# A change to a kernel

A Trainium2 kernel in Tile for eight cores. Each change is traced through the code before it is run; then its result is given, and at the end why.

## The inputs

From the reference program:

~~~python
kernel_name = 'mk_prb_d1_jaxref_r4_d8c6cd'
~~~

The reference program's inputs, by name, type and shape, before any split over the cores:

~~~text
L0_attn_x: bfloat16 [8, 1024, 256]
L0_attn_in_proj_w: bfloat16 [1160, 256]
L0_attn_conv_w: bfloat16 [640, 4]
L0_attn_conv_b: bfloat16 [640]
L0_attn_dt_bias: bfloat16 [8]
L0_attn_lambda_base: bfloat16 [8, 32]
L0_attn_theta_base: bfloat16 [8, 32]
L0_attn_theta_w1: bfloat16 [256, 48]
L0_attn_theta_w2: bfloat16 [48, 256]
L0_attn_viscosity_eta: bfloat16 [8, 32]
L0_attn_D: bfloat16 [8]
L0_attn_norm_w: bfloat16 [512]
L0_attn_out_proj_w: bfloat16 [256, 512]
L0_ffn_router_w: bfloat16 [256, 8]
L0_ffn_router_b: bfloat16 [8]
L0_ffn_expert_w: bfloat16 [8, 256, 256]
L0_ffn_expert_b: bfloat16 [8, 256]
~~~

## The kernel

This version passes the check below. Lines that stand in the diff are not repeated here, as marked.

~~~python
from contextlib import ExitStack
import concourse.tile as tile
from concourse import mybir
BF = mybir.dt.bfloat16
F32 = mybir.dt.float32
ACT = mybir.ActivationFunctionType
ALU = mybir.AluOpType
AX = mybir.AxisListType
PI = 3.14159265
TWO_PI = 6.283185
INV_2PI = 1.0 / 6.283185307179586
MAGIC = 12582912.0
LIM = 85.0
CORES = ("core_a", "core_b", "hbm")
def input_shard_spec():
    return {"L0_attn_x": (CORES, None, None)}
def bc(ap, axis, n):
    u = ap.unsqueeze(axis)
    shape = list(u.shape)
    shape[axis] = n
    return u.to_broadcast(shape)
def kernel(tc, ins, outs):
    nc = tc.nc
    out = outs[0]
    V, S, G, T, Y = nc.vector, nc.scalar, nc.gpsimd, nc.tensor, nc.sync
    x_d = ins["L0_attn_x"]
    win_d = ins["L0_attn_in_proj_w"]
    cw_d = ins["L0_attn_conv_w"]
    cb_d = ins["L0_attn_conv_b"]
# ... lines 30 to 35 stand in the diff
        wpa = early.enter_context(tc.sbuf_pool(name="worka", bufs=2))
        pp = es.enter_context(tc.psum_pool(name="ps", bufs=8))
        dp = es.enter_context(tc.tile_pool(name="dram", bufs=1, space=tile.bass.MemoryType.DRAM))
        es.enter_context(nc.allow_non_contiguous_dma(reason="small parameter loads"))
        es.enter_context(nc.allow_low_precision(reason="bf16 operands"))
        def C(name, shape, dt=BF):
            return cp.tile(shape, dt, name=name)
        def A(name, shape, dt=BF, tag=None):
            return ap_.tile(shape, dt, name=name, tag=tag or name)
        def ps(shape, dt=F32):
            full = pp.tile([128, 512] if dt == F32 else [128, 1024], dt, name="psb", tag="psb")
            n = 1
            for s in shape[1:]:
                n *= s
            ap = full[: shape[0], :n]
            if len(shape) == 3:
                ap = ap.rearrange("p (a b) -> p a b", a=shape[1])
            elif len(shape) == 4:
                ap = ap.rearrange("p (a b c) -> p a b c", a=shape[1], b=shape[2])
# ... lines 55 to 138 stand in the diff
                V.bn_stats(st[:, n], x_sb[:, n])
# ... lines 140 to 152 stand in the diff
                    T.transpose(p0[:, kk, n * 128 : n * 128 + 128], x_sb[:, 4 * hf + n, kk * 128 : kk * 128 + 128], ident[:])
            S.copy(xT[:, :, 512 * hf : 512 * hf + 512], p0)
        wdtT = A("wdtT", [128, 2, 8])
# ... lines 156 to 176 stand in the diff
        V.tensor_copy(dhl[:, 0], dtf)
        V.tensor_tensor(dhl[:, 1], dtf, dhl[:, 0], ALU.subtract)
        pdt = ps([128, 128], BF)
        T.transpose(pdt, dhl[:].rearrange("p a b -> p (a b)"), ident[:])
        dtT = A("dtT", [128, 128])
# ... lines 182 to 247 stand in the diff
        def bcproj(hf):
            sl = slice(512 * hf, 512 * hf + 512)
            p = ps([128, 512])
            for i, (k, kk) in enumerate([(k, kk) for k in range(4) for kk in range(2)]):
                T.matmul(p, wbT[:, kk, k], xnT[:, kk, 1 + k + 512 * hf : 513 + k + 512 * hf], start=i == 0, stop=i == 7)
            S.activation(bcs[:, sl], p, ACT.Silu, bias=cbbc[:])
# ... lines 254 to 290 stand in the diff
            for kk in range(2):
# ... lines 292 to 303 stand in the diff
                T.matmul(p, wzxT[:, kk, i * 512 + c * 128 : i * 512 + c * 128 + 128], xnT[:, kk, 4 + 512 * hf : 516 + 512 * hf], start=kk == 0, stop=kk == 1)
            return p
        def xproj(hf):
            for c in range(4):
                S.copy(xin[:, c, 4 + 512 * hf : 516 + 512 * hf], proj(1, hf, c))
        def zproj(hf):
            for c in range(4):
                S.activation(zs[:, c, 512 * hf : 512 * hf + 512], proj(0, hf, c), ACT.Silu)
        def conv(n):
            p = ps([128, 512])
            T.matmul(p, ones[0:1, :], cbx[:], start=True, stop=False, skip_group_check=True)
# ... lines 315 to 363 stand in the diff
            for e in range(8):
# ... lines 365 to 394 stand in the diff
            for dd in range(2):
                T.transpose(p[:, c, dd * 128 : dd * 128 + 128], wo[:, dd, c * 128 : c * 128 + 128], ident[:])
        for c in range(4):
            V.tensor_scalar(woT[:, c], p[:, c], nw[:, c : c + 1], None, ALU.mult)
# ... lines 399 to 477 stand in the diff
~~~

## The check

Each version is built for the chip and then run in the instruction-level simulator with its race detector on. The run must end, and the outputs must be finite and agree with the reference within bounds. A version can fail by a data race, a semaphore race, a deadlock, NaN or inf, wrong values, a read of memory that it has not written, or a refusal by the build. The simulator fills memory that was never written with NaN and refuses most reads of bytes that still belong to an earlier tile. Tile gives a tile its slot at its first write; tiles of one tag take their slots in the order in which the code first writes them, while other ready work may be reordered; a deadlock over slots is found when the kernel is built. The race detector takes semaphore waits and drains, with what follows from them, as order. Queue order serves between TensorE's matmuls and transposes, except in the row-tile case below; on another engine it does not order a compute instruction's write after an earlier compute instruction's read, whatever the distance. It also counts as data races, when nothing orders them, two engines on one PSUM bank and 32-partition quadrant, reads included; two matmuls from different row tiles of one tiling mode into one bank and quadrant; and two Pool instructions in which different Q7 cores both read or both write the same 16 partitions, the cores being counted from each operand's start partition. A wait on an engine's compute instruction covers its earlier compute instructions. Most reads of SBUF or PSUM bytes last written under another tensor's name are refused, padding included.

## Change 1, to the kernel above

~~~diff
--- before.py
+++ after.py
@@ -30,6 +30,8 @@
     with ExitStack() as es:
         cp = es.enter_context(tc.sbuf_pool(name="const", bufs=1))
         wpc = es.enter_context(tc.sbuf_pool(name="workc", bufs=2))
+        xpool = es.enter_context(tc.sbuf_pool(name="xpool", bufs=2))
+        es.enter_context(tc.manual_schedule())
         early = ExitStack()
         es.callback(early.close)
         ap_ = early.enter_context(tc.sbuf_pool(name="early", bufs=1))
@@ -55,84 +57,79 @@
             return ap
         x_sb = C("x_sb", [128, 8, 256])
         xv = x_d[0].rearrange("(n p) d -> p n d", p=128)
+        xn = A("xn", [128, 8, 256], tag="xn_dg")
+        xT = A("xT", [128, 2, 1024], tag="xT_wzxT")
+        t1a = A("t1a", [49, 1024])
+        wbk = A("wbk", [128, 4, 256], tag="wbk_bcs")
+        wbT = A("wbT", [128, 2, 4, 128], tag="wbT_wo")
+        wzx = A("wzx", [128, 8, 256])
+        xin = A("xin", [128, 4, 1028])
+        wdt = A("wdt", [8, 256])
+        w1 = A("w1", [128, 2, 48])
+        w2a = A("w2a", [49, 256])
+        wbc = A("wbc", [128, 256])
+        cwall = A("cwall", [128, 5, 4])
+        etlb = A("etlb", [128, 2, 2])
+        cbbc = A("cbbc", [128, 1])
+        dtb = A("dtb", [128, 8])
+        rw = A("rw", [128, 2, 8])
+        rbb = A("rbb", [128, 8])
+        db = A("db", [128, 8])
+        cbx = A("cbx", [1, 512])
+        nw = A("nw", [128, 4])
+        ew = C("ew", [128, 2, 8, 256])
+        eb = C("eb", [8, 256])
+        ident = C("ident", [128, 128])
+        ones = C("ones", [128, 128])
+        negh = C("negh", [128, 8], F32)
+        mask = C("mask", [128, 128])
+        dmat = C("dmat", [128, 2, 2, 2, 128])
+        ud = C("ud", [128, 2, 2, 2, 1024])
+        S.preload_act_table_set("natural_log_exp_and_others")
         Y.dma_start(x_sb[:, 0:4], xv[:, 0:4])
         S.dma_start(x_sb[:, 4:8], xv[:, 4:8])
-        wdt = A("wdt", [8, 256])
         Y.dma_start(wdt[:], win_d[1152:1160])
-        dtb = A("dtb", [128, 8])
-        G.dma_start(dtb[:], ins["L0_attn_dt_bias"][:].partition_broadcast(128))
-        rw = A("rw", [128, 2, 8])
+        S.dma_start(cwall[:], cw_d.rearrange("(c p) k -> p c k", p=128))
+        Y.dma_start(wbc[:], win_d[1024:1152])
+        Y.dma_start(w1[:], ins["L0_attn_theta_w1"].rearrange("(c p) e -> p c e", p=128))
         S.dma_start(rw[:], ins["L0_ffn_router_w"].rearrange("(c p) e -> p c e", p=128))
-        w1 = A("w1", [128, 2, 48])
-        Y.dma_start(w1[:], ins["L0_attn_theta_w1"].rearrange("(c p) e -> p c e", p=128))
-        w2a = A("w2a", [49, 256])
         Y.dma_start(w2a[:48], ins["L0_attn_theta_w2"][:, :])
         S.dma_start(w2a[48:49], ins["L0_attn_theta_base"].rearrange("h k -> (h k)").unsqueeze(0))
-        wbc = A("wbc", [128, 256])
-        Y.dma_start(wbc[:], win_d[1024:1152])
-        cwall = A("cwall", [128, 5, 4])
-        S.dma_start(cwall[:], cw_d.rearrange("(c p) k -> p c k", p=128))
-        etlb = A("etlb", [128, 2, 2])
-        G.dma_start(etlb[:, 0], ins["L0_attn_viscosity_eta"].rearrange("(c j) k -> (j k) c", j=4))
-        G.dma_start(etlb[:, 1], ins["L0_attn_lambda_base"].rearrange("(c j) k -> (j k) c", j=4))
-        cbbc = A("cbbc", [128, 1])
+        S.dma_start(etlb[:, 0], ins["L0_attn_viscosity_eta"].rearrange("(c j) k -> (j k) c", j=4))
+        S.dma_start(etlb[:, 1], ins["L0_attn_lambda_base"].rearrange("(c j) k -> (j k) c", j=4))
+        Y.dma_start(wzx[:, 4:8], win_d[512:1024].rearrange("(c p) d -> p c d", p=128))
+        Y.dma_start(cbx[:], cb_d[0:512].unsqueeze(0))
+        Y.dma_start(wzx[:, 0:4], win_d[0:512].rearrange("(c p) d -> p c d", p=128))
+        for kk in range(2):
+            Y.dma_start(ew[:, kk], ins["L0_ffn_expert_w"][:, kk * 128 : kk * 128 + 128].rearrange("e p d -> p e d"))
+        Y.dma_start(eb[:], ins["L0_ffn_expert_b"][:, :])
+        Y.dma_start(nw[:], ins["L0_attn_norm_w"].rearrange("(c p) -> p c", p=128))
+        G.memset(negh[:], -0.5)
+        G.memset(ident[:], 1.0)
+        G.affine_select(ident[:], ident[:], [[-1, 128]], ALU.is_equal, 0.0, base=0, channel_multiplier=1)
+        G.dma_start(dtb[:], ins["L0_attn_dt_bias"][:].partition_broadcast(128))
+        G.dma_start(rbb[:], ins["L0_ffn_router_b"][:].partition_broadcast(128))
+        G.dma_start(db[:], ins["L0_attn_D"][:].partition_broadcast(128))
         for g in range(2):
             for r in range(2):
                 q = g * 2 + r
                 G.dma_start(cbbc[32 * q : 32 * q + 32], cb_d[512 + 64 * g : 576 + 64 * g].rearrange("(k r) -> k r", r=2)[:, r : r + 1])
-        rbb = A("rbb", [128, 8])
-        G.dma_start(rbb[:], ins["L0_ffn_router_b"][:].partition_broadcast(128))
-        db = A("db", [128, 8])
-        G.dma_start(db[:], ins["L0_attn_D"][:].partition_broadcast(128))
-        wzx = A("wzx", [128, 8, 256])
-        Y.dma_start(wzx[:, 4:8], win_d[512:1024].rearrange("(c p) d -> p c d", p=128))
-        cbx = A("cbx", [1, 512])
-        Y.dma_start(cbx[:], cb_d[0:512].unsqueeze(0))
-        ew = C("ew", [128, 2, 8, 256])
-        for kk in range(2):
-            Y.dma_start(ew[:, kk], ins["L0_ffn_expert_w"][:, kk * 128 : kk * 128 + 128].rearrange("e p d -> p e d"))
-        eb = C("eb", [8, 256])
-        Y.dma_start(eb[:], ins["L0_ffn_expert_b"][:, :])
-        Y.dma_start(wzx[:, 0:4], win_d[0:512].rearrange("(c p) d -> p c d", p=128))
-        wo = A("wo", [128, 2, 512])
-        Y.dma_start(wo[:], ins["L0_attn_out_proj_w"].rearrange("(c p) e -> p c e", p=128))
-        nw = A("nw", [128, 4])
-        Y.dma_start(nw[:], ins["L0_attn_norm_w"].rearrange("(c p) -> p c", p=128))
-        ident = C("ident", [128, 128])
-        V.memset(ident[:], 1.0)
-        G.affine_select(ident[:], ident[:], [[-1, 128]], ALU.is_equal, 0.0, base=0, channel_multiplier=1)
-        ones = C("ones", [128, 128])
         V.memset(ones[:], 1.0)
-        negh = C("negh", [128, 8], F32)
-        V.memset(negh[:], -0.5)
         one8 = A("one8", [128, 8], F32)
         V.memset(one8[:], 1.0)
-        on512 = A("on512", [128, 512])
-        V.memset(on512[:], 1.0)
         lim = A("lim", [128, 128])
         V.memset(lim[:], LIM)
         hpi = A("hpi", [128, 1], F32)
         V.memset(hpi[:], PI / 2)
         wei = A("wei", [128, 8], F32)
-        G.iota(wei[:], [[-1, 8]], base=8, channel_multiplier=0, allow_small_or_imprecise_dtypes=True)
-        sel = A("sel", [128, 8, 2, 4, 32])
-        selb = wpa.tile([128, 8, 2, 4, 32], BF, name="selb", tag="xe")
-        V.memset(sel[:], 1.0)
-        V.memset(selb[:], 1.0)
-        pat = [[-8, 8], [-4, 2], [-1, 4], [0, 32]]
-        G.affine_select(sel[:], sel[:], pat, ALU.is_equal, 0.0, base=0, channel_multiplier=1)
-        G.affine_select(selb[:], selb[:], pat, ALU.is_equal, 0.0, base=-64, channel_multiplier=1)
-        V.tensor_tensor(sel[:], sel[:], selb[:], ALU.add)
-        mask = C("mask", [128, 128])
-        V.memset(mask[:], 1.0)
-        G.affine_select(mask[:], mask[:], [[1, 128]], ALU.is_ge, 0.0, base=0, channel_multiplier=-1)
+        xnT = C("xnT", [128, 2, 1028])
+        V.memset(xnT[:, :, 0:4], 0.0)
+        V.memset(xin[:, :, 0:4], 0.0)
+        id2 = A("id2", [128, 64])
+        sel = A("sel", [128, 64, 32])
         st = A("st", [128, 8, 6], F32)
         mv = A("mv", [128, 8, 2], F32)
         rstd = A("rstd", [128, 8], F32)
-        xn = A("xn", [128, 8, 256], tag="xn_dg")
-        xT = A("xT", [128, 2, 1024], tag="xT_wzxT")
-        xnT = C("xnT", [128, 2, 1028])
-        V.memset(xnT[:, :, 0:4], 0.0)
         for hf in range(2):
             sl = slice(4 * hf, 4 * hf + 4)
             for n in range(4 * hf, 4 * hf + 4):
@@ -140,13 +137,11 @@
                 V.bn_aggr(mv[:, n], st[:, n])
             V.tensor_scalar(rstd[:, sl], mv[:, sl, 1], 1e-5, None, ALU.add)
             G.tensor_tensor(rstd[:, sl], rstd[:, sl], negh[:, 0:4], ALU.pow)
+        V.tensor_tensor(id2[:], ident[:, 0:64], ident[:, 64:128], ALU.add)
+        S.copy(sel[:], bc(id2[:], 2, 32))
+        for hf in range(2):
             for n in range(4 * hf, 4 * hf + 4):
                 V.tensor_scalar(xn[:, n], x_sb[:, n], mv[:, n, 0:1], rstd[:, n : n + 1], ALU.subtract, ALU.mult)
-            p1 = ps([128, 2, 512], BF)
-            for kk in range(2):
-                for n in range(4):
-                    T.transpose(p1[:, kk, n * 128 : n * 128 + 128], xn[:, 4 * hf + n, kk * 128 : kk * 128 + 128], ident[:])
-            V.tensor_copy(xnT[:, :, 4 + 512 * hf : 516 + 512 * hf], p1)
             p0 = ps([128, 2, 512], BF)
             for kk in range(2):
                 for n in range(4):
@@ -156,21 +151,46 @@
         pw = ps([128, 2, 8], BF)
         for kk in range(2):
             T.transpose(pw[:, kk], wdt[:, kk * 128 : kk * 128 + 128], ident[:8, :8])
-        V.tensor_copy(wdtT[:], pw)
+        for hf in range(2):
+            p1 = ps([128, 2, 512], BF)
+            for kk in range(2):
+                for n in range(4):
+                    T.transpose(p1[:, kk, n * 128 : n * 128 + 128], xn[:, 4 * hf + n, kk * 128 : kk * 128 + 128], ident[:])
+            V.tensor_copy(xnT[:, :, 4 + 512 * hf : 516 + 512 * hf], p1)
+            if hf == 0:
+                V.tensor_copy(wdtT[:], pw)
+        G.iota(wei[:], [[-1, 8]], base=8, channel_multiplier=0, allow_small_or_imprecise_dtypes=True)
+        G.memset(t1a[:], 1.0)
+        G.memset(mask[:], 1.0)
+        G.affine_select(mask[:], mask[:], [[1, 128]], ALU.is_ge, 0.0, base=0, channel_multiplier=-1)
         pr = ps([128, 8, 16])
         for n in range(8):
             for kk in range(2):
                 T.matmul(pr[:, n, 8:16], xnT[:, kk, 4 + n * 128 : 132 + n * 128], wdtT[:, kk], start=kk == 0, stop=kk == 1)
-        for n in range(8):
-            for kk in range(2):
-                T.matmul(pr[:, n, 0:8], xT[:, kk, n * 128 : n * 128 + 128], rw[:, kk], start=kk == 0, stop=kk == 1)
+        pt1 = []
+        for hf in range(2):
+            p = ps([48, 512])
+            for kk in range(2):
+                T.matmul(p, w1[:, kk], xnT[:, kk, 4 + 512 * hf : 516 + 512 * hf], start=kk == 0, stop=kk == 1)
+            pt1.append(p)
         da = A("da", [128, 8, 8], F32)
         dab = A("dab", [128, 8, 8], F32)
-        dt = C("dt", [128, 8, 8], F32)
+        dt = A("dt", [128, 8, 8], F32)
         V.tensor_tensor(da[:], pr[:, :, 8:16], bc(dtb[:], 1, 8), ALU.add)
         V.scalar_tensor_tensor(dab[:], da[:], -1.0, da[:], ALU.mult, ALU.max)
         S.activation(dab[:], dab[:], ACT.Exp, scale=-1.0)
         S.activation(dab[:], dab[:], ACT.Ln, bias=one8[:, 0:1])
+        S.preload_act_table_set("silu_and_others")
+        for hf in range(2):
+            S.activation(t1a[:48, 512 * hf : 512 * hf + 512], pt1[hf], ACT.Tanh)
+        for n in range(8):
+            for kk in range(2):
+                T.matmul(pr[:, n, 0:8], xT[:, kk, n * 128 : n * 128 + 128], rw[:, kk], start=kk == 0, stop=kk == 1)
+        pcs = ps([128, 8])
+        for kk in range(2):
+            T.matmul(pcs, ones[:], rw[:, kk], start=kk == 0, stop=kk == 1)
+        for k in range(4):
+            V.tensor_scalar(wbk[:, k], wbc[:], cwall[:, 4, k : k + 1], None, ALU.mult)
         V.scalar_tensor_tensor(dt[:], da[:], 0.0, dab[:], ALU.max, ALU.add)
         dhl = A("dhl", [128, 2, 64])
         dtf = dt[:].rearrange("p n h -> p (n h)")
@@ -182,66 +202,98 @@
         V.tensor_copy(dtT[:], pdt)
         etl = A("etl", [128, 2, 2], F32)
         V.tensor_copy(etl[:], etlb[:])
-        t1a = A("t1a", [49, 1024])
-        V.memset(t1a[:], 1.0)
-        for hf in range(2):
-            p = ps([48, 512])
-            for kk in range(2):
-                T.matmul(p, w1[:, kk], xnT[:, kk, 4 + 512 * hf : 516 + 512 * hf], start=kk == 0, stop=kk == 1)
-            S.activation(t1a[:48, 512 * hf : 512 * hf + 512], p, ACT.Tanh)
+        pwb = ps([128, 2, 4, 128], BF)
+        for kk in range(2):
+            for k in range(4):
+                T.transpose(pwb[:, kk, k], wbk[:, k, kk * 128 : kk * 128 + 128], ident[:])
+        lg = A("lg", [128, 8, 8], F32)
+        l2 = A("l2", [128, 8, 8], F32)
+        l3 = A("l3", [128, 8, 8], F32)
+        lm = A("lm", [128, 8], F32)
+        gate = A("gate", [128, 8], F32)
+        oh = A("oh", [128, 8, 8])
+        cs = A("cs", [128, 8], F32)
+        ohT = C("ohT", [8, 1024])
+        ohd = dp.tile([8, 8, 128], BF, name="ohd")
+        def router1():
+            V.tensor_copy(cs[:], pcs)
+            V.tensor_tensor(l2[:], bc(cs[:], 1, 8), bc(mv[:, :, 0], 2, 8), ALU.mult)
+            V.tensor_tensor(lg[:], pr[:, :, 0:8], l2[:], ALU.subtract)
+            V.tensor_tensor(lg[:], lg[:], bc(rstd[:], 2, 8), ALU.mult)
+            V.tensor_tensor(lg[:], lg[:], bc(rbb[:], 1, 8), ALU.add)
+            V.tensor_reduce(lm[:], lg[:], AX.X, ALU.max)
+            V.tensor_tensor(lg[:], lg[:], bc(lm[:], 2, 8), ALU.subtract)
+            V.scalar_tensor_tensor(l3[:], lg[:], 0.0, bc(wei[:], 1, 8), ALU.is_ge, ALU.mult)
+            V.tensor_reduce(lm[:], l3[:], AX.X, ALU.max)
+            V.tensor_tensor(l3[:], l3[:], bc(lm[:], 2, 8), ALU.is_equal)
+        def router2():
+            V.tensor_reduce(gate[:], l2[:], AX.X, ALU.add)
+            V.reciprocal(gate[:], gate[:])
+            V.tensor_tensor(oh[:], l3[:], bc(gate[:], 2, 8), ALU.mult)
+            poh = ps([8, 1024], BF)
+            for n in range(8):
+                T.transpose(poh[:, n * 128 : n * 128 + 128], oh[:, n], ident[:])
+            V.tensor_copy(ohT[:], poh)
+            Y.dma_start(ohd[:].rearrange("n e t -> e n t"), ohT[:].rearrange("e (n t) -> e n t", n=8))
         eu = A("eu", [128, 2, 1024])
         ev = A("ev", [128, 2, 1024])
         co = A("co", [128, 2, 1024])
         si = A("si", [128, 2, 1024])
         ldt = A("ldt", [128, 2, 1024], F32)
         plast = A("plast", [128, 2], F32)
-        def theta(hf):
+        FD = C("FD", [128, 2, 8], F32)
+        class Th:
+            pass
+        def theta_a(hf):
+            ths = []
             for h in range(2):
+                th = Th()
                 sl = slice(512 * hf, 512 * hf + 512)
-                p = ps([128, 512])
-                T.matmul(p, w2a[:, h * 128 : h * 128 + 128], t1a[:, sl], start=True, stop=True)
+                th.p = ps([128, 512])
+                T.matmul(th.p, w2a[:, h * 128 : h * 128 + 128], t1a[:, sl], start=True, stop=True)
                 q = ps([128, 4, 128])
                 for n in range(4):
-                    T.matmul(q[:, n], sel[:, 4 * hf + n, h].rearrange("p j k -> p (j k)"), dtT[:], start=True, stop=True)
-                q = q.rearrange("p n t -> p (n t)")
-                thc = wpa.tile([128, 512], F32, name="thc", tag="thc")
-                thd = wpa.tile([128, 512], F32, name="thd", tag="thd")
-                V.tensor_scalar(thc[:], p, PI / 2, -PI / 2, ALU.min, ALU.max)
-                S.activation(ldt[:, h, sl], thc[:], ACT.Square)
-                V.scalar_tensor_tensor(thd[:], thc[:], INV_2PI, q, ALU.mult, ALU.mult)
-                ph = wpa.tile([128, 512], F32, name="ph", tag="ph")
+                    i = 8 * (4 * hf + n) + 4 * h
+                    T.matmul(q[:, n], sel[:, i : i + 4].rearrange("p j k -> p (j k)"), dtT[:], start=True, stop=True)
+                th.q = q.rearrange("p n t -> p (n t)")
+                th.dtr = wpa.tile([128, 512], F32, name="dtr", tag="dtr", bufs=4)
+                th.thc = wpa.tile([128, 512], F32, name="thc", tag="thc")
+                th.thd = wpa.tile([128, 512], F32, name="thd", tag="thd")
+                th.ph = th.thc
+                V.tensor_scalar(th.thc[:], th.p, PI / 2, -PI / 2, ALU.min, ALU.max)
+                S.activation(ldt[:, h, sl], th.thc[:], ACT.Square)
+                S.copy(th.dtr[:], th.q)
+                G.tensor_scalar(ldt[:, h, sl], ldt[:, h, sl], etl[:, 0, h : h + 1], etl[:, 1, h : h + 1], ALU.mult, ALU.add)
+                G.tensor_tensor(ldt[:, h, sl], ldt[:, h, sl], th.dtr[:], ALU.mult)
+                V.scalar_tensor_tensor(th.thd[:], th.thc[:], INV_2PI, th.q, ALU.mult, ALU.mult)
+                ths.append(th)
+            for h in range(2):
+                th = ths[h]
                 init = 0.0 if hf == 0 else plast[:, h : h + 1]
-                V.tensor_tensor_scan(ph[:], on512[:], thd[:], init, ALU.mult, ALU.add)
+                V.tensor_tensor_scan(th.ph[:], bc(one8[:, 0], 1, 512), th.thd[:], init, ALU.mult, ALU.add)
                 if hf == 0:
-                    V.tensor_copy(plast[:, h : h + 1], ph[:, 511:512])
-                G.tensor_scalar(ldt[:, h, sl], ldt[:, h, sl], etl[:, 0, h : h + 1], etl[:, 1, h : h + 1], ALU.mult, ALU.add)
-                V.tensor_tensor(ldt[:, h, sl], ldt[:, h, sl], q, ALU.mult)
+                    V.tensor_copy(plast[:, h : h + 1], th.ph[:, 511:512])
+                V.tensor_scalar(th.thd[:], th.ph[:], MAGIC, MAGIC, ALU.add, ALU.subtract)
+                G.tensor_tensor(th.ph[:], th.ph[:], th.thd[:], ALU.subtract)
                 for n in range(4):
                     tl = slice(512 * hf + 128 * n, 512 * hf + 128 * n + 128)
                     V.tensor_tensor_scan(ldt[:, h, tl], ldt[:, h, tl], lim[:], 0.0, ALU.add, ALU.min)
-                V.tensor_scalar(thd[:], ph[:], MAGIC, MAGIC, ALU.add, ALU.subtract)
-                V.tensor_tensor(ph[:], ph[:], thd[:], ALU.subtract)
-                S.activation(si[:, h, sl], ph[:], ACT.Sin, scale=TWO_PI)
-                S.activation(thd[:], ph[:], ACT.Abs)
-                S.activation(co[:, h, sl], thd[:], ACT.Sin, scale=-TWO_PI, bias=hpi[:])
-            return sl
-        def exps(hf):
+            return ths
+        def theta_sin(hf, ths):
+            sl = slice(512 * hf, 512 * hf + 512)
+            for h in range(2):
+                th = ths[h]
+                S.activation(si[:, h, sl], th.ph[:], ACT.Sin, scale=TWO_PI)
+                S.activation(th.thd[:], th.ph[:], ACT.Abs)
+                S.activation(co[:, h, sl], th.thd[:], ACT.Sin, scale=-TWO_PI, bias=hpi[:])
+        def theta_exp(hf, ths):
             sl = slice(512 * hf, 512 * hf + 512)
             S.activation(eu[:, :, sl], ldt[:, :, sl], ACT.Exp, scale=-1.0)
             S.activation(ev[:, :, sl], ldt[:, :, sl], ACT.Exp)
-        wbk = A("wbk", [128, 4, 256], tag="wbk_bcs")
-        for k in range(4):
-            V.tensor_scalar(wbk[:, k], wbc[:], cwall[:, 4, k : k + 1], None, ALU.mult)
-        wbT = A("wbT", [128, 2, 4, 128])
-        p = ps([128, 2, 4, 128], BF)
-        for kk in range(2):
-            for k in range(4):
-                T.transpose(p[:, kk, k], wbk[:, k, kk * 128 : kk * 128 + 128], ident[:])
-        for kk in range(2):
-            S.copy(
-                wbT[:, kk].rearrange("p t (g r k) -> p (t g) r k", g=2, r=2),
-                p[:, kk].rearrange("p t (g k r) -> p (t g) r k", g=2, r=2),
-            )
+            a, b = (1, 5) if hf == 0 else (5, 8)
+            S.activation(FD[:, :, a:b], ldt[:].rearrange("p h (n t) -> p h n t", t=128)[:, :, a - 1 : b - 1, 127], ACT.Exp, scale=-1.0)
+            for h in range(2):
+                G.tensor_tensor(ev[:, h, sl], ev[:, h, sl], ths[h].dtr[:], ALU.mult)
         bcs = A("bcs", [128, 1024], tag="wbk_bcs")
         bcd = dp.tile([2, 4, 32, 512], BF, name="bcd")
         rep = A("rep", [128, 4, 1024])
@@ -254,37 +306,33 @@
             Y.dma_start(bcd[hf].rearrange("q k t -> (q k) t"), bcs[:, sl])
             for j in range(4):
                 Y.dma_start(rep[32 * j : 32 * j + 32, :, sl], bcd[hf].rearrange("q k t -> k q t"))
-        ud = C("ud", [128, 2, 2, 2, 1024])
-        G.memset(ud[:], 0.0)
         vv = C("vv", [128, 2, 2, 1024])
         uu = C("uu", [128, 2, 2, 1024])
-        FD = C("FD", [128, 2, 8], F32)
-        def uv(hf):
+        def uv(hf, g):
             sl = slice(512 * hf, 512 * hf + 512)
             def W(nm):
                 return wpa.tile([128, 2, 512], BF, name=nm, tag=nm, bufs=2 if nm == "ta" else 1)
             def rp(q):
                 return bc(rep[:, q, sl], 1, 2)
-            esu, esv = W("esu"), W("esv")
-            ecu, ecv = eu[:, :, sl], ev[:, :, sl]
-            V.tensor_tensor(esu[:], ecu, si[:, :, sl], ALU.mult)
-            V.tensor_tensor(ecu, ecu, co[:, :, sl], ALU.mult)
-            V.tensor_tensor(esv[:], ecv, si[:, :, sl], ALU.mult)
-            V.tensor_tensor(ecv, ecv, co[:, :, sl], ALU.mult)
-            esu, esv = esu[:], esv[:]
+            e, tr = (ev, "esv") if g else (eu, "esu")
+            es_ = W(tr)
+            ec = e[:, :, sl]
+            V.tensor_tensor(es_[:], ec, si[:, :, sl], ALU.mult)
+            V.tensor_tensor(ec, ec, co[:, :, sl], ALU.mult)
+            es_ = es_[:]
             Br, Bi, Cr, Ci = rp(0), rp(1), rp(2), rp(3)
-            for dst, a, b, c, d, op in (
-                (uu[:, 0], Cr, ecu, Ci, esu, ALU.subtract),
-                (uu[:, 1], Cr, esu, Ci, ecu, ALU.add),
-                (vv[:, 0], Br, ecv, Bi, esv, ALU.add),
-                (vv[:, 1], Br, esv, Bi, ecv, ALU.subtract),
-            ):
+            if g == 0:
+                todo = ((uu[:, 0], Cr, ec, Ci, es_, ALU.subtract), (uu[:, 1], Cr, es_, Ci, ec, ALU.add))
+            else:
+                todo = ((vv[:, 0], Br, ec, Bi, es_, ALU.add), (vv[:, 1], Br, es_, Bi, ec, ALU.subtract))
+            for dst, a, b, c, d, op in todo:
                 ta, tb = W("ta"), W("tb")
                 V.tensor_tensor(ta[:], b, a, ALU.mult)
                 V.tensor_tensor(tb[:], d, c, ALU.mult)
                 V.tensor_tensor(dst[:, :, sl], ta[:], tb[:], op)
-            for j in range(4):
-                Y.dma_start(ud[32 * j : 32 * j + 32, :, :, j % 2, sl].rearrange("p a b t -> p (a b) t"), uu[32 * j : 32 * j + 32, :, :, sl].rearrange("p a b t -> p (a b) t"))
+            if g == 0:
+                for j in range(4):
+                    Y.dma_start(ud[32 * j : 32 * j + 32, :, :, j % 2, sl].rearrange("p a b t -> p (a b) t"), uu[32 * j : 32 * j + 32, :, :, sl].rearrange("p a b t -> p (a b) t"))
         wzxT = A("wzxT", [128, 2, 1024], tag="xT_wzxT")
         def wz_t(i):
             p = ps([128, 2, 512], BF)
@@ -292,12 +340,8 @@
                 for c in range(4):
                     T.transpose(p[:, kk, c * 128 : c * 128 + 128], wzx[:, 4 * i + c, kk * 128 : kk * 128 + 128], ident[:])
             S.copy(wzxT[:, :, 512 * i : 512 * i + 512], p)
-        xin = A("xin", [128, 4, 1028])
-        G.memset(xin[:, :, 0:4], 0.0)
-        dg = A("dg", [128, 4, 4, 128], tag="xn_dg")
         zs = C("zs", [128, 4, 1024])
-        xd = C("xd", [128, 8, 512])
-        xD = C("xD", [128, 8, 512])
+        xs = C("xs", [128, 8, 512])
         def proj(i, hf, c):
             p = ps([128, 512])
             for kk in range(2):
@@ -315,49 +359,19 @@
             for c in range(4):
                 for k in range(4):
                     T.matmul(p[:, c * 128 : c * 128 + 128], xin[:, c, 1 + k + n * 128 : 129 + k + n * 128], dg[:, c, k], start=False, stop=c == 3 and k == 3, skip_group_check=True)
-            xs = wpa.tile([128, 512], BF, name="xs", tag="xs", bufs=2)
-            S.activation(xs[:], p, ACT.Silu)
-            x3 = xs[:].rearrange("p (h e) -> p h e", h=8)
-            G.tensor_tensor(xd[:, n].rearrange("p (h e) -> p h e", h=8), x3, bc(dt[:, n], 2, 64), ALU.mult)
-            G.tensor_tensor(xD[:, n].rearrange("p (h e) -> p h e", h=8), x3, bc(db[:], 2, 64), ALU.mult)
-        lg = A("lg", [128, 8, 8], F32)
-        l2 = A("l2", [128, 8, 8], F32)
-        lm = A("lm", [128, 8], F32)
-        gate = A("gate", [128, 8], F32)
-        oh = A("oh", [128, 8, 8])
-        cs = A("cs", [128, 8], F32)
-        ohT = C("ohT", [8, 1024])
-        ohd = dp.tile([8, 8, 128], BF, name="ohd")
-        def router():
-            pcs = ps([128, 8])
-            for kk in range(2):
-                T.matmul(pcs, ones[:], rw[:, kk], start=kk == 0, stop=kk == 1)
-            V.tensor_copy(cs[:], pcs)
-            V.tensor_tensor(l2[:], bc(cs[:], 1, 8), bc(mv[:, :, 0], 2, 8), ALU.mult)
-            V.tensor_tensor(lg[:], pr[:, :, 0:8], l2[:], ALU.subtract)
-            V.tensor_tensor(lg[:], lg[:], bc(rstd[:], 2, 8), ALU.mult)
-            V.tensor_tensor(lg[:], lg[:], bc(rbb[:], 1, 8), ALU.add)
-            V.tensor_reduce(lm[:], lg[:], AX.X, ALU.max)
-            V.tensor_tensor(lg[:], lg[:], bc(lm[:], 2, 8), ALU.subtract)
-            S.activation(l2[:], lg[:], ACT.Exp)
-            V.tensor_reduce(gate[:], l2[:], AX.X, ALU.add)
-            V.reciprocal(gate[:], gate[:])
-            V.scalar_tensor_tensor(l2[:], lg[:], 0.0, bc(wei[:], 1, 8), ALU.is_ge, ALU.mult)
-            V.tensor_reduce(lm[:], l2[:], AX.X, ALU.max)
-            V.tensor_tensor(l2[:], l2[:], bc(lm[:], 2, 8), ALU.is_equal)
-            V.tensor_tensor(oh[:], l2[:], bc(gate[:], 2, 8), ALU.mult)
-            poh = ps([8, 1024], BF)
-            for n in range(8):
-                T.transpose(poh[:, n * 128 : n * 128 + 128], oh[:, n], ident[:])
-            V.tensor_copy(ohT[:], poh)
-            Y.dma_start(ohd[:].rearrange("n e t -> e n t"), ohT[:].rearrange("e (n t) -> e n t", n=8))
+            S.activation(xs[:, n], p, ACT.Silu)
         t0 = C("t0", [128, 8, 256], F32)
-        def moe(n):
-            o = wpa.tile([128, 8, 128], BF, name="ohb", tag="ohb", bufs=2)
-            Y.dma_start(o[:].rearrange("p e t -> p (e t)"), ohd[n].rearrange("e t -> (e t)").partition_broadcast(128))
-            xe = wpa.tile([128, 2, 8, 128], BF, name="xe", tag="xe", bufs=2)
-            for kk in range(2):
-                (G if n % 4 else V).tensor_tensor(xe[:, kk], bc(xnT[:, kk, 4 + n * 128 : 132 + n * 128], 1, 8), o[:], ALU.mult)
+        ohbs = {}
+        def ohb_load(m):
+            o = xpool.tile([128, 2, 8, 128], BF, name="ohb", tag="ohb")
+            Y.dma_start(o[:].rearrange("p n e t -> p (n e t)"), ohd[2 * m : 2 * m + 2].rearrange("n e t -> (n e t)").partition_broadcast(128))
+            ohbs[2 * m], ohbs[2 * m + 1] = o[:, 0], o[:, 1]
+        def moe_xe(n, E):
+            xe = xpool.tile([128, 2, 8, 128], BF, name="xe", tag="xe")
+            for kk in range(2):
+                E.tensor_tensor(xe[:, kk], bc(xnT[:, kk, 4 + n * 128 : 132 + n * 128], 1, 8), ohbs[n], ALU.mult)
+            return xe
+        def moe_mm(n, xe):
             pm = ps([128, 256])
             T.matmul(pm, ident[:], x_sb[:, n], start=True, stop=False)
             T.matmul(pm, ohT[:, n * 128 : n * 128 + 128], eb[:], start=False, stop=False)
@@ -365,30 +379,55 @@
                 for kk in range(2):
                     T.matmul(pm, xe[:, kk, e], ew[:, kk, e], start=False, stop=e == 7 and kk == 1)
             S.copy(t0[:, n], pm)
-        with tc.manual_schedule(engines={mybir.EngineType.Activation}):
-            theta(0)
-            bcproj(0)
-            bcproj(1)
-            theta(1)
-            wz_t(1)
-            xproj(0)
-            exps(0)
-            exps(1)
-            S.activation(FD[:, :, 1:8], ldt[:].rearrange("p h (n t) -> p h n t", t=128)[:, :, 0:7, 127], ACT.Exp, scale=-1.0)
-            router()
-            xproj(1)
-            uv(0)
-            for c in range(4):
-                for k in range(4):
-                    V.tensor_scalar(dg[:, c, k], ident[:], cwall[:, c, k : k + 1], None, ALU.mult)
-            wz_t(0)
-            for n in range(8):
-                conv(n)
-            uv(1)
-            for hf in range(2):
-                zproj(hf)
-            for n in range(8):
-                moe(n)
+        th0 = theta_a(0)
+        for kk in range(2):
+            S.copy(
+                wbT[:, kk].rearrange("p t (g r k) -> p (t g) r k", g=2, r=2),
+                pwb[:, kk].rearrange("p t (g k r) -> p (t g) r k", g=2, r=2),
+            )
+        bcproj(0)
+        bcproj(1)
+        wo = A("wo", [128, 2, 512], tag="wbT_wo")
+        Y.dma_start(wo[:], ins["L0_attn_out_proj_w"].rearrange("(c p) e -> p c e", p=128))
+        router1()
+        th1 = theta_a(1)
+        dg = A("dg", [128, 4, 4, 128], tag="xn_dg")
+        G.tensor_tensor(dg[:].rearrange("p c k t -> p (c k) t"), bc(ident[:], 1, 16), bc(cwall[:, 0:4].rearrange("p c k -> p (c k)"), 2, 128), ALU.mult)
+        for j in range(2):
+            for h in range(2):
+                G.tensor_tensor(dmat[:, j, h], bc(ident[:], 1, 2), bc(db[:, 4 * h + 2 * j : 4 * h + 2 * j + 2], 2, 128), ALU.mult)
+        theta_sin(0, th0)
+        wz_t(1)
+        theta_exp(0, th0)
+        S.activation(l2[:], lg[:], ACT.Exp)
+        xproj(0)
+        xproj(1)
+        router2()
+        theta_sin(1, th1)
+        theta_exp(1, th1)
+        G.memset(ud[:], 0.0)
+        uv(0, 0)
+        wz_t(0)
+        conv(0)
+        conv(1)
+        ohb_load(0)
+        ohb_load(1)
+        uv(0, 1)
+        xes = {}
+        xes[0] = moe_xe(0, G)
+        xes[1] = moe_xe(1, G)
+        uv(1, 0)
+        for n in range(2, 5):
+            conv(n)
+        zproj(0)
+        moe_mm(0, xes[0])
+        for n in range(5, 8):
+            conv(n)
+        zproj(1)
+        moe_mm(1, xes[1])
+        uv(1, 1)
+        ohb_load(2)
+        ohb_load(3)
         woT = C("woT", [128, 4, 256])
         p = ps([128, 4, 256], BF)
         for c in range(4):
@@ -399,79 +438,123 @@
         early.close()
         lp = es.enter_context(tc.sbuf_pool(name="late", bufs=1, reuse_waits="tile"))
         S32 = C("S32", [128, 2, 2, 64], F32)
-        V.memset(S32[:], 0.0)
         every = lp.tile([128, 8, 8, 256], BF, name="every")
-        mine = lp.tile([128, 8, 256], BF, name="mine")
+        mine = C("mine", [128, 8, 256])
         Sbd = []
         for i in range(2):
             s = C("Sbd%d" % i, [128, 2, 2, 128])
-            V.memset(s[:], 0.0)
+            G.memset(s[:], 0.0)
             Sbd.append(s)
         wp = wpc
-        with tc.collective(replica_groups=[list(range(8))], shared_outs=[every[:]], sems=8) as cc:
-            for n in range(8):
-                hf, o = n // 4, (n % 4) * 128
-                tsl = slice(n * 128, n * 128 + 128)
-                ms = wp.tile([128, 8, 128], BF, name="ms", tag="ms")
-                pj = [ps([128, 2, 256]) for _ in range(2)]
+        def m_mm(n):
+            tsl = slice(n * 128, n * 128 + 128)
+            pj = [ps([128, 2, 256]) for _ in range(2)]
+            for j in range(2):
+                T.matmul(pj[j].rearrange("p a b -> p (a b)"), ident[:], dmat[:, j].rearrange("p h a t -> p (h a t)"), start=True, stop=False, skip_group_check=True)
+            for h in range(2):
+                for ri in range(2):
+                    for j in range(2):
+                        rs = slice(64 * j, 64 * j + 64)
+                        T.matmul(pj[j][:, h], vv[rs, ri, h, tsl], ud[rs, ri, h, :, tsl], start=False, stop=h == 1 and ri == 1, tile_position=(64 * j, 0), skip_group_check=True)
+            return pj
+        def m_ev(pj):
+            ms = wp.tile([128, 8, 128], BF, name="ms", tag="ms")
+            for j in range(2):
+                V.tensor_tensor(ms[:, 4 * j : 4 * j + 4], pj[j].rearrange("p h (a t) -> p (h a) t", a=2), bc(mask[:], 1, 4), ALU.mult)
+            return ms
+        def y_mm(n, ms):
+            tsl = slice(n * 128, n * 128 + 128)
+            py = [ps([128, 2, 128]) for _ in range(2)]
+            for j in range(2):
+                for h in range(2):
+                    for i in range(2):
+                        hd = 4 * h + 2 * j + i
+                        T.matmul(py[j][64 * i : 64 * i + 64, h], xs[:, n, hd * 64 : hd * 64 + 64], ms[:, 4 * j + 2 * h + i], start=h == 0, stop=n == 0 and h == 1, skip_group_check=True)
+            if n:
                 for h in range(2):
                     for ri in range(2):
                         for j in range(2):
                             rs = slice(64 * j, 64 * j + 64)
-                            T.matmul(pj[j][:, h], vv[rs, ri, h, tsl], ud[rs, ri, h, :, tsl], start=ri == 0, stop=ri == 1, tile_position=(64 * j, 0))
-                for j in range(2):
-                    V.tensor_tensor(ms[:, 4 * j : 4 * j + 4], pj[j].rearrange("p h (a t) -> p (h a) t", a=2), bc(mask[:], 1, 4), ALU.mult)
-                py = [ps([128, 2, 128]) for _ in range(2)]
-                for j in range(2):
-                    for h in range(2):
-                        c = 2 * h + j
-                        T.matmul(py[j][:, h], xD[:, n, c * 128 : c * 128 + 128], ident[:], start=h == 0, stop=False, skip_group_check=True)
-                        for i in range(2):
-                            hd = 2 * c + i
-                            T.matmul(py[j][64 * i : 64 * i + 64, h], xd[:, n, hd * 64 : hd * 64 + 64], ms[:, 4 * j + 2 * h + i], start=False, stop=n == 0 and h == 1, skip_group_check=True)
-                if n:
-                    for h in range(2):
-                        for ri in range(2):
-                            for j in range(2):
-                                rs = slice(64 * j, 64 * j + 64)
-                                T.matmul(py[j][:, h], Sbd[n % 2][rs, ri, h], uu[rs, ri, h, tsl], start=False, stop=h == 1 and ri == 1, tile_position=(64 * j, 0), skip_group_check=True)
+                            T.matmul(py[j][:, h], Sbd[n % 2][rs, ri, h], uu[rs, ri, h, tsl], start=False, stop=h == 1 and ri == 1, tile_position=(64 * j, 0), skip_group_check=True)
+            return py
+        def v_t(n):
+            tsl = slice(n * 128, n * 128 + 128)
+            pv = ps([128, 4, 128], BF)
+            for ri in range(2):
+                for h in range(2):
+                    T.transpose(pv[:, ri * 2 + h], vv[:, ri, h, tsl], ident[:])
+            vT = wp.tile([128, 4, 128], BF, name="vT", tag="vT")
+            S.copy(vT[:], pv)
+            return vT
+        def s_mm(n, vT):
+            pd = ps([128, 2, 2, 64])
+            for ri in range(2):
+                for h in range(2):
+                    for j in range(4):
+                        hd = 4 * h + j
+                        T.matmul(pd[32 * j : 32 * j + 32, ri, h], vT[:, ri * 2 + h, 32 * j : 32 * j + 32], xs[:, n, hd * 64 : hd * 64 + 64], start=True, stop=True, tile_position=(0, 32 * j))
+            return pd
+        def s_up(n, pd):
+            if n == 0:
+                V.tensor_copy(S32[:], pd)
+            else:
+                for h in range(2):
+                    V.scalar_tensor_tensor(S32[:, :, h], S32[:, :, h], FD[:, h, n : n + 1], pd[:, :, h], ALU.mult, ALU.add)
+            Fb = bc(bc(FD[:, :, n + 1], 1, 2), 3, 64)
+            Sb = wp.tile([128, 2, 2, 64], BF, name="Sb", tag="Sb")
+            G.tensor_tensor(Sb[:], S32[:], Fb, ALU.mult)
+            for j in range(4):
+                d = Sbd[(n + 1) % 2][32 * j : 32 * j + 32, :, :, 64 * (j % 2) : 64 * (j % 2) + 64]
+                if j < 2:
+                    G.tensor_copy(d, Sb[32 * j : 32 * j + 32])
+                else:
+                    S.copy(d, Sb[32 * j : 32 * j + 32])
+        def g_ev(n, py):
+            tsl = slice(n * 128, n * 128 + 128)
+            g = wp.tile([128, 4, 128], BF, name="g", tag="g")
+            for j in range(2):
+                V.tensor_tensor(g[:, j::2], py[j], zs[:, j::2, tsl], ALU.mult)
+            g2 = wp.tile([128, 4, 128], BF, name="g2", tag="g2")
+            S.activation(g2[:], g[:], ACT.Square)
+            return g, g2
+        def o_mm(g, g2):
+            po = ps([128, 257])
+            for c in range(4):
+                T.matmul(po[:, 256:257], g2[:, c], ones[:, 0:1], start=c == 0, stop=c == 3)
+            for c in range(4):
+                T.matmul(po[:, 0:256], g[:, c], woT[:, c], start=c == 0, stop=c == 3)
+            return po
+        def rg_(po):
+            rg = wp.tile([128, 1], F32, name="rg", tag="rg")
+            V.tensor_scalar(rg[:], po[:, 256:257], 1.0 / 512, 1e-5, ALU.mult, ALU.add)
+            G.tensor_tensor(rg[:], rg[:], negh[:, 0:1], ALU.pow)
+            return rg
+        pj = m_mm(0)
+        vT = v_t(0)
+        ms = m_ev(pj)
+        pd = s_mm(0, vT)
+        pools = {2: V, 3: G, 4: V, 5: G, 6: V, 7: G}
+        with tc.collective(replica_groups=[list(range(8))], shared_outs=[every[:]], sems=8) as cc:
+            for n in range(8):
+                py = y_mm(n, ms)
                 if n < 7:
-                    pv = ps([128, 4, 128], BF)
-                    for ri in range(2):
-                        for h in range(2):
-                            T.transpose(pv[:, ri * 2 + h], vv[:, ri, h, tsl], ident[:])
-                    vT = wp.tile([128, 4, 128], BF, name="vT", tag="vT")
-                    S.copy(vT[:], pv)
-                    pd = ps([128, 2, 2, 64])
-                    for ri in range(2):
-                        for h in range(2):
-                            for j in range(4):
-                                hd = 4 * h + j
-                                T.matmul(pd[32 * j : 32 * j + 32, ri, h], vT[:, ri * 2 + h, 32 * j : 32 * j + 32], xd[:, n, hd * 64 : hd * 64 + 64], start=True, stop=True, tile_position=(0, 32 * j))
-                    if n == 0:
-                        V.tensor_copy(S32[:], pd)
-                    else:
-                        for h in range(2):
-                            V.scalar_tensor_tensor(S32[:, :, h], S32[:, :, h], FD[:, h, n : n + 1], pd[:, :, h], ALU.mult, ALU.add)
-                    Fb = bc(bc(FD[:, :, n + 1], 1, 2), 3, 64)
-                    Sb = wp.tile([128, 2, 2, 64], BF, name="Sb", tag="Sb")
-                    G.tensor_tensor(Sb[:], S32[:], Fb, ALU.mult)
-                    for j in range(4):
-                        G.tensor_copy(Sbd[(n + 1) % 2][32 * j : 32 * j + 32, :, :, 64 * (j % 2) : 64 * (j % 2) + 64], Sb[32 * j : 32 * j + 32])
-                g = wp.tile([128, 4, 128], BF, name="g", tag="g")
-                for j in range(2):
-                    V.tensor_tensor(g[:, j::2], py[j], zs[:, j::2, tsl], ALU.mult)
-                g2 = wp.tile([128, 4, 128], BF, name="g2", tag="g2")
-                S.activation(g2[:], g[:], ACT.Square)
-                po = ps([128, 257])
-                for c in range(4):
-                    T.matmul(po[:, 256:257], g2[:, c], ones[:, 0:1], start=c == 0, stop=c == 3)
-                for c in range(4):
-                    T.matmul(po[:, 0:256], g[:, c], woT[:, c], start=c == 0, stop=c == 3)
-                rg = wp.tile([128, 1], F32, name="rg", tag="rg")
-                V.tensor_scalar(rg[:], po[:, 256:257], 1.0 / 512, 1e-5, ALU.mult, ALU.add)
-                G.tensor_tensor(rg[:], rg[:], negh[:, 0:1], ALU.pow)
+                    s_up(n, pd)
+                    pj = m_mm(n + 1)
+                g, g2 = g_ev(n, py)
+                if n < 7:
+                    ms = m_ev(pj)
+                if n < 6:
+                    vT = v_t(n + 1)
+                po = o_mm(g, g2)
+                if n < 6:
+                    xes[n + 2] = moe_xe(n + 2, pools[n + 2])
+                rg = rg_(po)
+                if n < 6:
+                    pd = s_mm(n + 1, vT)
+                    moe_mm(n + 2, xes[n + 2])
                 V.scalar_tensor_tensor(mine[:, n], po[:, 0:256], rg[:], t0[:, n], ALU.mult, ALU.add)
                 inc = cc.remote_dma_broadcast_einops(every[:, n], mine[:, n], remote_sem=cc.sems[n], repeat="R p f -> S p R f")
                 cc.wait_inc(cc.sems[n], inc, acquire=[every[:, n]])
-                Y.dma_start(out[:, n * 128 : n * 128 + 128].rearrange("r p d -> p r d"), every[:, n])
+                if n:
+                    Y.dma_start(out[:, (n - 1) * 128 : n * 128].rearrange("r p d -> p r d"), every[:, n - 1])
+            Y.dma_start(out[:, 7 * 128 : 8 * 128].rearrange("r p d -> p r d"), every[:, 7])
~~~

### Trace

1. Hunks in order.
- Pools: adds `xpool` (bufs=2) and enters `tc.manual_schedule()` with no engine list for the whole body. `worka` keeps `bufs=2`.
- Loads: tiles declared early, DMAs reordered, `ident` and `negh` memset on Pool. `on512` and `selb` go; `sel` becomes `[128, 64, 32]`.
- Norm: transposes split; `wdtT`, `wei`, `t1a` and `mask` moved.
- Router: split into `router1` and `router2`, with the `Exp` between them and a new `l3`.
- Theta: split into `theta_a`, `theta_sin` and `theta_exp`. New tag `dtr` (bufs=4); `th.ph = th.thc` replaces the `ph` tag.
- `uv` is split by g. `dt` moves into `ev`, D into `dmat`; `xd` and `xD` become `xs`.
- MoE: split, with `ohb` covering two blocks.
- Driver order is new: `theta_a(0)`, bcproj, `router1`, `theta_a(1)`, then `theta_sin(0)`.
- Final loop is pipelined; `mine` moves to const; output DMAs lag one trip.

2. Is SBUF space exceeded? Bytes per partition:
- Const: x_sb 4096, ew 8192, eb 512, ident and ones 512, negh 32, mask 256, dmat 2048, ud 16384, xnT 4112, ohT 2048, FD 64, vv/uu/zs/xs/t0 40960, woT 2048, S32 1024, mine 4096, Sbd 2048 = 88432.
- `workc`: 2 × about 5664 = 11328. `xpool`: 2 × (4096 + 4096) = 16384.
- Early: about 69478 (eu/ev/co/si 16384, ldt and rep 16384, xin 8224, eight 4096 or 2048 tiles, small ones).
- `worka`: thc 4096, thd 4096, dtr 8192, esu and esv 4096, ta 4096, tb 2048 = 26624.
- The sum is about 212246, against about 208 KiB. Padding of the small tiles adds a few hundred bytes. It fits narrowly, though omitted lines might hold another small tile. The late `every` (32768) replaces the early pools.

3. PSUM slots up to `theta_a(0)`: do eight banks suffice? `pr` lives until `router1`, `pcs` likewise, and `pwb` until the `wbT` copies after `theta_a(0)`. `theta_a(0)` takes four more (`p` and `q` for h=0,1), so seven live from a free pool of eight. The readers of those four (`tensor_scalar`, `S.copy(th.dtr)`, `scalar_tensor_tensor`) all sit inside `theta_a`, so they free in order.

4. Is the merged `th.ph = th.thc` safe inside one call? `S.activation(ldt, th.thc, ACT.Square)` and the `thd` product read thc; the scan then overwrites it. Tracked accesses on one tile make the scan wait. The scan's first operand is `bc(one8[:, 0], 1, 512)`, written by `V.memset(one8[:], 1.0)`, F32, starting in the same quadrant as `thd`. That closes.

5. How long do the theta tiles live across calls? `wpa` is `sbuf_pool(name="worka", bufs=2)`, and
`th.thc = wpa.tile([128, 512], F32, name="thc", tag="thc")`
`th.thd = wpa.tile([128, 512], F32, name="thd", tag="thd")`
carry no `bufs=`, so each tag has two slots; `dtr` alone has four. `theta_a(0)`, h=0 writes thc#0, h=1 writes thc#1; both slots are full. The last uses of thc#0 are in `theta_sin(0, th0)`: `S.activation(si[:, h, sl], th.ph[:], ACT.Sin, ...)` and `S.activation(th.thd[:], th.ph[:], ACT.Abs)`. The last use of thd#0 is the cosine `Sin` there. Neither tile can be released before those instructions.

6. Run the driver: `th0 = theta_a(0)`; wbT copies; `bcproj(0)`, `bcproj(1)`; `router1()`; `th1 = theta_a(1)`. At h=0, `V.tensor_scalar(th.thc[:], th.p, ...)` first-writes thc#2, which needs the slot of thc#0 or thc#1. Both await ScalarE instructions of `theta_sin(0, th0)`, which is printed after `theta_a(1)`, `dg` and `dmat`.

7. Could ScalarE simply run ahead to `theta_sin(0)`? The body runs under `tc.manual_schedule()`, whose earlier form was confined to `engines={...Activation}`, so it keeps ScalarE in written order. Written before `theta_sin(0)` on ScalarE is theta_a(1)'s `S.activation(ldt[:, h, sl], th.thc[:], ACT.Square)`, which reads thc#2. The Trainium skill states that ScalarE's queue is strict FIFO, so nothing overtakes it. The cycle is: VectorE's write of thc#2 waits for the release of thc#0; that waits for ScalarE's Sin and Abs; they stand behind Square; Square waits for VectorE's write of thc#2.

8. Could some earlier use release the slots? `theta_a(0)`'s Pool subtraction `G.tensor_tensor(th.ph[:], th.ph[:], th.thd[:], ...)` writes into the very thc slot whose value `theta_sin` consumes, so the tile is live in content too. No spare slot is printed. The old code used both trigonometric calls inside `theta(hf)`, so its rotation closed before the next half; this order removes that. `dtr` shows the contrast: th0's two and th1's two are live together until `theta_exp`, and four slots carry them.

9. Remaining places, briefly.
- FD: hf=0 writes 1:5 from blocks 0..3, hf=1 writes 5:8 from 4..6; the last `s_up(6)` reads `FD[:, :, 7]`. Covered.
- `sel`: index `8*(4hf+n)+4h` ends at 60, slice 60:64. In bounds; `id2` adds the two halves of `ident`, matching hi and lo rows of dhl.
- `dmat[:, j, h]` holds heads 4h+2j and 4h+2j+1, matching `ms[:, 4j+2h+i]`. The identity matmul starts the whole bank and later ones add; each `pj[j]` receives row tile 64j only, so no two row tiles of that mode share a bank.
- `py`: the h=0 start for each i clears only its two quadrants; h=1 overwrites with bits clear; n≥1 then accumulates.
- `ohb`: loads 0 and 1 fill both slots; `ohb_load(2)` needs blocks 0 and 1 consumed, and `moe_xe(0, G)`, `moe_xe(1, G)` come earlier. `ohb_load(3)` waits for `moe_xe` of blocks 2 and 3, later on VectorE and Pool but not behind that SP DMA; `Y` traffic in the loop reaches outputs only afterwards.

10. Weighing: values and PSUM flags come out consistent, and space is narrow but fits on the printed tiles. The cycle over `thc` (and likewise `thd`) in steps 6 and 7 is certain under the written order and should be met when slots are assigned at build. The forecast is a deadlock.

Verdict before the run: it deadlocks (chance of passing: 5 in 100).

### Result

The version deadlocked.

~~~text
concourse.bass_interp.DeadlockException: Deadlock detected!
Tile thc_469 (needed by I-471, InstTensorScalarPtr from kernel.py::263) is waiting for a slot of tag 'thc' (without tag= or offset=, a tile's tag is its name) of pool 'worka' (bufs=2); all of that tag's slots are held by thc_377, thc_393.
If the tiles on a line above must be live at the same time, raise bufs= for their tag or give some of them another tag.
Core 0, ins I-472, InstActivation from kernel.py::264 deadlocked waiting for instruction I-471, InstTensorScalarPtr from kernel.py::263 to complete in instruction I-472
Core 0, ins I-473, InstTensorCopy from kernel.py::265 deadlocked waiting for instruction I-472, InstActivation from kernel.py::264 to start in instruction I-473
Core 0, ins I-474, InstTensorScalarPtr from kernel.py::266 deadlocked waiting for instruction I-472, InstActivation from kernel.py::264 to complete in instruction I-474
Core 0, ins I-475, InstTensorTensor from kernel.py::267 deadlocked waiting for instruction I-473, InstTensorCopy from kernel.py::265 to complete in instruction I-475
Core 0, ins I-475, InstTensorTensor from kernel.py::267 deadlocked waiting for instruction I-474, InstTensorScalarPtr from kernel.py::266 to complete in instruction I-475
Core 0, ins I-476, InstTensorScalarPtr from kernel.py::268 deadlocked waiting for instruction I-473, InstTensorCopy from kernel.py::265 to complete in instruction I-476
Core 0, ins I-476, InstTensorScalarPtr from kernel.py::268 deadlocked waiting for instruction I-471, InstTensorScalarPtr from kernel.py::263 to complete in instruction I-476
Core 0, ins I-487, InstTensorScalarPtr from kernel.py::263 deadlocked waiting for instruction I-476, InstTensorScalarPtr from kernel.py::268 to start in instruction I-487
Core 0, ins I-487, InstTensorScalarPtr from kernel.py::263 deadlocked waiting for instruction I-471, InstTensorScalarPtr from kernel.py::263 to start in instruction I-487
Core 0, ins I-488, InstActivation from kernels/tile_
~~~

## Trying a fix

Steps 5 to 7 found it: `thc_469` is `theta_a(1)`'s first `thc`; `thc_377` and `thc_393` are th0's, held for `theta_sin(0, th0)`. I-471 is its clamp, I-472 the Square ahead of that call. Moving the call before `theta_a(1)` frees `thd` too, without SBUF. `ohb_load(3)` likewise precedes its slot's last readers.

~~~diff
--- before.py
+++ after.py
@@ -391,4 +391,5 @@
         Y.dma_start(wo[:], ins["L0_attn_out_proj_w"].rearrange("(c p) e -> p c e", p=128))
         router1()
+        theta_sin(0, th0)
         th1 = theta_a(1)
         dg = A("dg", [128, 4, 4, 128], tag="xn_dg")
@@ -397,5 +398,4 @@
             for h in range(2):
                 G.tensor_tensor(dmat[:, j, h], bc(ident[:], 1, 2), bc(db[:, 4 * h + 2 * j : 4 * h + 2 * j + 2], 2, 128), ALU.mult)
-        theta_sin(0, th0)
         wz_t(1)
         theta_exp(0, th0)
@@ -428,5 +428,4 @@
         uv(1, 1)
         ohb_load(2)
-        ohb_load(3)
         woT = C("woT", [128, 4, 256])
         p = ps([128, 4, 256], BF)
@@ -549,4 +548,6 @@
                 if n < 6:
                     xes[n + 2] = moe_xe(n + 2, pools[n + 2])
+                if n == 1:
+                    ohb_load(3)
                 rg = rg_(po)
                 if n < 6:
~~~

Every Sin and Abs on th0 now precedes the next `thc` and `thd` writes, so two slots suffice; `dtr` still has four. `ohb_load(3)` follows the reads of blocks 2 and 3 and precedes block 6's use. No bytes are added, but the SBUF total of about 212246 against about 208 KiB is narrow, and the deadlock may have hidden a race in this large change. Chance of passing: 72 in 100.

The patched version passed the check.

The run confirms that the order now builds and passes, and that the space suffices; the patched version was not run on a chip. The early `theta_sin(0, th0)` cures the fault. It gives up the written order in which `theta_a(1)` could start before the first half's `Sin` and `Abs`. No run tested the `ohb_load(3)` hunk alone: that load stood before its slot's last readers, but no cycle through it was shown. Its move leaves the order of the printed SP DMAs as it was, and in either place the load waits for the reads of blocks 2 and 3.

## Why change 1 failed

The rule comes from the message: tiles of one tag that must be live together need as many slots. Two old `thc` tiles and the new one exceed two slots. Before the change, `theta(hf)` held both `Sin` calls and the `Abs`, so each half's last reads were written before the next half's first writes, and two slots were enough.

On a chip. The build stops while the instructions are being ordered, so no program exists and nothing reaches a chip.

The trace in hindsight. The deciding steps are 5 to 7. The message confirms the tag, the pool, both holders and the wait of I-472 on I-471. Step 7's claim that ScalarE keeps the written order was read off the scope of `tc.manual_schedule()`; the deadlock bears it out.

Step 2 is false in "eight 4096 or 2048 tiles": the early pool has seven such slots, four of 4096 (`xn_dg`, `xT_wzxT`, `wzx`, `sel`) and three of 2048 (`t1a`, `wbk_bcs`, `wbT_wo`). Its total of 69478 recounts correctly. Its allowance for a tile in omitted lines is unfounded, since every omitted range stands in the diff. The patched version adds no tile and passes, so the space does suffice.

To carry over. When a rotating-slot helper is split into phases and the phases are reordered under a manual schedule, count for each tag the tiles still awaiting a later phase when the next call first writes its own, add the tiles that it writes, and compare with `bufs`. Too few slots make a deadlock only where a phase that would free a slot cannot run before the new write; otherwise the write only waits.
